# A change to a kernel

A Trainium2 kernel in raw Bass. Each change is traced through the code before it is run; then its result is given, and at the end why.

## The inputs

From the reference program:

~~~python
kernel_name = 'mk_macaron_d1_jaxref_r4_fb0402'
_drawn_inputs = setup_inputs
def setup_inputs(seed: int=0):
    np.random.seed(seed)
    _w = jnp.asarray
    def _L0_attn_setup():
        import jax, jax.numpy as jnp
        import numpy as np
        DIM_EMB = 256
        NUM_HEADS = 16
        DIM_HEAD = DIM_EMB // NUM_HEADS
        key = jax.random.key(seed)
        k1, k2, k3 = jax.random.split(key, 3)
        x = jax.random.normal(k1, (4, 512, DIM_EMB), dtype=jnp.float32)
        w_qkv = jax.random.normal(k2, (3 * NUM_HEADS * DIM_HEAD, DIM_EMB), dtype=jnp.float32) * DIM_EMB ** (-0.5)
        w_out = jax.random.normal(k3, (DIM_EMB, NUM_HEADS * DIM_HEAD), dtype=jnp.float32) * (NUM_HEADS * DIM_HEAD) ** (-0.5)
        return {'x': x, 'w_qkv': w_qkv, 'w_out': w_out}
    _L0_attn_in = _L0_attn_setup()
    def _L0_ffn_setup():
        import jax, jax.numpy as jnp
        import numpy as np
        BLOCK = 16
        _GRID = jnp.array([0.0, 0.5, 1.0, 1.5, 2.0, 3.0, 4.0, 6.0], dtype=jnp.float32)
        _MID = jnp.array([0.25, 0.75, 1.25, 1.75, 2.5, 3.5, 5.0], dtype=jnp.float32)
        def fp4_quant_dequant(x):
            shape = x.shape
            xb = x.reshape(shape[:-1] + (shape[-1] // BLOCK, BLOCK))
            scale = jnp.max(jnp.abs(xb), axis=-1, keepdims=True) / 6.0
            scale = jnp.maximum(scale, jnp.float32(1e-12))
            xn = xb / scale
            idx = jnp.searchsorted(_MID, jnp.abs(xn))
            q = _GRID[idx] * jnp.sign(xn) * scale
            return q.reshape(shape)
        def fp4_linear(x, w):
            xq = fp4_quant_dequant(x)
            wq = fp4_quant_dequant(w)
            return jnp.einsum('bsk,nk->bsn', xq, wq)
        key = jax.random.key(seed)
        k1, k2, k3, k4 = jax.random.split(key, 4)
        H, I = (256, 704)
        x = jax.random.normal(k1, (4, 1024, H), dtype=jnp.float32)
        w_gate = jax.random.normal(k2, (I, H), dtype=jnp.float32) * 0.02
        w_up = jax.random.normal(k3, (I, H), dtype=jnp.float32) * 0.02
        w_down = jax.random.normal(k4, (H, I), dtype=jnp.float32) * 0.02
        return {'x': x, 'w_gate': w_gate, 'w_up': w_up, 'w_down': w_down}
    _L0_ffn_in = _L0_ffn_setup()
    _d = {'L0_attn_x': _L0_attn_in['x'], 'L0_attn_w_qkv': _L0_attn_in['w_qkv'], 'L0_attn_w_out': _L0_attn_in['w_out'], 'L0_ffn_w_gate': _L0_ffn_in['w_gate'], 'L0_ffn_w_up': _L0_ffn_in['w_up'], 'L0_ffn_w_down': _L0_ffn_in['w_down']}
    _x0 = _d['L0_attn_x']
    _d['L0_attn_x'] = jax.random.normal(jax.random.fold_in(jax.random.key(seed), 1), (4, 2048, 256), dtype=_x0.dtype)
    del _x0
    return _d
def setup_inputs(seed=0):
    import zlib
    import numpy as np
    out = dict(_drawn_inputs(seed))
    spreads = {}
    factors = {}
    for name, (base, spread) in spreads.items():
        noise = np.random.default_rng([zlib.crc32(name.encode()), seed]).standard_normal(out[name].shape)
        drawn = base * np.exp(spread * noise) if base else spread * noise
        out[name] = jnp.asarray(drawn.astype(out[name].dtype))
    for name, factor in factors.items():
        out[name] = (out[name] * factor).astype(out[name].dtype)
    return out
~~~

## The kernel

This version passes the check below. Parts that the changes do not touch are left out, as marked.

~~~python
from contextlib import ExitStack
import numpy as np
import concourse.bass as bass
from concourse import mybir
ALU = mybir.AluOpType
ACT = mybir.ActivationFunctionType
AX = mybir.AxisListType
F32 = mybir.dt.float32
F16 = mybir.dt.float16
I32 = mybir.dt.int32
P = 128
D = 256
I = 704
H = 16
DH = 16
B, S = 4, 2048
KT = S // P
NT = B * KT
# ... lines 19 to 23 left out
HALF_ROWS = I - EVEN * P
EPS = 1e-5
CHUNK = 4
# ... lines 27 to 34 left out
def spread(scale, width):
    return scale.unsqueeze(2).broadcast_to([P, width // BLK, BLK])
def staged(eng, step, n, back, ahead, unroll=2):
    lo = -(-(back + 2) // unroll) * unroll
    hi = lo + (n - ahead - lo) // unroll * unroll
    for i in range(-ahead, lo):
        step(i, i % unroll, lambda k, i=i: 0 <= i + k < n)
    with eng.Fori(lo, hi - unroll + 1, unroll) as i:
        for u in range(unroll):
            step(i + u, u, lambda k: True)
    for i in range(hi, n + back):
        step(i, i % unroll, lambda k, i=i: 0 <= i + k < n)
def batches(eng, body):
    body(0)
    with eng.Fori(1, B) as b:
        body(b)
PARTS = 2
PAIRS = 3 * DH
NEG = 3
ROWS = NEG + PAIRS
MAX_ROW = 64
LOADS = 4
# ... lines 57 to 59 left out
GROUP = P // DH
OUT_MOVES = 8
def load_head(sp, m, Q, K, n, row, loaded, lo=0, hi=LOADS):
    q, k = (m.qk_parts[s].rearrange("a (g d) t -> a g d t", d=DH) for s in range(2))
    moves = ((Q, 0, 2, q[0:1, n].broadcast_to([2, DH, S])), (K, 0, 2, k[0:2, n]), (Q, 2, 1, q[1:2, n]), (K, 2, 1, k[0:1, n]))
    for to, at, times, ap in moves[lo:hi]:
        sp.dma_start(to[row + at * DH:row + (at + times) * DH, :], ap).then_inc(loaded, 16)
class Memory:
    def group(self, n):
        return self.first_group[:] if n == 0 else self.va[:, (n - 1) * S:n * S]
def store_head(sp, m, g):
    n, h = g // GROUP, g % GROUP
    rows = m.group(n)
    for c in range(4):
        sp.dma_start(rows[h * DH:(h + 1) * DH, c * 512:(c + 1) * 512], m.OT[32 * c:32 * c + DH, :]).then_inc(m.out_moved, 16)
        sp.dma_start(m.denom[h * DH + 4 * c:h * DH + 4 * (c + 1), :],
                     m.OT[32 * c + DH:32 * c + DH + 1, :].rearrange("o (j q) -> o j q", q=P)).then_inc(m.out_moved, 16)
def spread_denominators(sp, m, n):
    sp.wait_ge(m.denom_inverted, n + 1)
    sp.dma_start(m.denom_home.rearrange("h (p q) -> (h p) q", q=P), m.denom[:]).then_inc(m.denom_stored, 16)
    sp.wait_ge(m.denom_stored, 16 * (n + 1))
    if n > 0:
        sp.wait_ge(m.out_scaled, 4 * n)
    for h in range(GROUP):
        sp.dma_start(m.factor[h * DH:(h + 1) * DH, :], m.denom_home[h:h + 1, :].broadcast_to([DH, S])).then_inc(m.factor_loaded, 16)
# ... lines 85 to 96 stand in the diff
    with ExitStack() as ctx:
        def sb(name, shape, dt=F32):
            return ctx.enter_context(nc.sbuf_tensor(name, shape, dt))
        def sem(name):
            return ctx.enter_context(nc.semaphore(name))
        gu = sb("w_raw", [P, W1])[:]
        gu3 = gu.rearrange("p (r d) -> p r d", d=D)
        qkv_raw = sb("qkv_raw", [P, 6, D])
        out_raw = sb("out_raw", [P, KD, D])
        scaled = m.va[:, 0:W1]
        rounder = m.va[:, W1:2 * W1]
        NB = W1 // BLK
        W0 = I // P * D
        amax, scale, inv = (sb(n, [P, NB]) for n in ("w_amax", "w_scale", "w_inv"))
        ps = ctx.enter_context(nc.psum_tensor("w_ps", [P, 8, 512], F32))
        gate_loaded, up_loaded, proj_loaded = (sem(n) for n in ("gate_w_loaded", "up_w_loaded", "proj_w_loaded"))
        half = I - (I // P) * P
        full = I // P
        ident_zero, ident_ready = sem("ident_zero"), sem("ident_ready")
        dve_step = sem("w_dve_step")
        gu_quantised = sem("gate_up_quantised")
        turned, kept = sem("w_turned"), sem("w_kept")
        jobs = []
        for k in range(KD):
            for r in range(0, 6, 4):
                n = min(4, 6 - r)
                jobs.append(([qkv_raw[:, r + j, k * P:(k + 1) * P] for j in range(n)],
                             m.w_qkvT[:, k, r * P:(r + n) * P], P))
            jobs.append(([out_raw[:, j, k * P:(k + 1) * P] for j in range(KD)], m.w_outT[:, k, :], P))
        first_quantised = len(jobs)
        for k in range(KD):
            for r in range(0, GU, 4):
                n = min(4, GU - r)
                jobs.append(([gu3[:, r + j, k * P:(k + 1) * P] for j in range(n)],
                             m.w_guT[:, k, r * P:(r + n) * P], P))
        with nc.Block() as block:
            @block.sync
            def _(sp):
                def load_x(n):
                    lo, hi, loaded = m.x_pieces[n]
                    b = lo // KT
                    sp.dma_start(m.x[:, lo:hi, :], x[b].rearrange("(p k) d -> p k d", k=KT)[:, lo - b * KT:hi - b * KT, :]).then_inc(loaded, 16)
                sp.dma_start(gu3[:, 0:full, :], w_gate[0:full * P, :].rearrange("(r p) d -> p r d", p=P)).then_inc(gate_loaded, 16)
                load_x(0)
                sp.dma_start(gu3[0:half, full, :], w_gate[full * P:I, :]).then_inc(up_loaded, 16)
                sp.dma_start(gu3[half:P, full, :], w_up[0:half, :]).then_inc(up_loaded, 16)
                sp.dma_start(gu3[:, full + 1:GU, :], w_up[half:I, :].rearrange("(r p) d -> p r d", p=P)).then_inc(up_loaded, 16)
# ... lines 144 to 149 left out
            def _(pool):
# ... lines 151 to 157 left out
            def _(pe):
                pe.wait_ge(ident_ready, 2)
                pe.wait_ge(proj_loaded, 32)
                for j, (pieces, _, rows) in enumerate(jobs):
# ... lines 162 to 165 left out
                    for k, piece in enumerate(pieces):
                        last = nc.tensor.transpose(ps[0:rows, j % 8, k * P:(k + 1) * P], piece, m.ident[:])
                    last.then_inc(turned, 1)
            @block.scalar
            def _(act):
                for j, (pieces, to, rows) in enumerate(jobs):
# ... lines 172 to 174 left out
                    nc.scalar.copy(to, ps[0:rows, j % 8, 0:len(pieces) * P]).then_inc(kept, 1)
                norm.roots(act, 1, FIRST, KT)
            @block.vector
            def _(dve):
# ... lines 179 to 185 left out
                def quantise(lo, hi, quantised):
                    at = slice(lo // BLK, hi // BLK)
                    r, s, M = gu[:, lo:hi], scaled[:, lo:hi], rounder[:, lo:hi]
                    nc.vector.tensor_scalar(scale[:, at], amax[:, at], 1.0 / 6.0, TINY, ALU.mult, ALU.max).then_inc(dve_step, 1)
# ... lines 190 to 197 left out
                    nc.vector.tensor_tensor(blocks_of(r), blocks_of(s), spread(scale[:, at], hi - lo), ALU.mult).then_inc(quantised, 1)
                dve.wait_ge(gate_loaded, 16)
                largest(0, W0)
                _, _, x_loaded = m.x_pieces[0]
# ... lines 202 to 211 left out
                _, _, x_loaded = m.x_pieces[1]
# ... lines 213 to 218 left out
class FirstLead:
# ... lines 220 to 222 left out
    def __init__(self, nc, m, norm, ctx):
        self.nc, self.m = nc, m
        self.starts = {lo: loaded for lo, _, loaded in m.x_pieces[2:]}
        self.late = LateNorm(nc, m, norm, KT, 2, self.x_ready, True)
        self.dn_step, self.dn_quantised, self.dn_turned, self.dn_kept, self.half_copied = (
            ctx.enter_context(nc.semaphore(n)) for n in ("dn_w_step", "dn_quantised", "dn_w_turned", "dn_w_kept", "w_half_copied"))
        W = KD * I
        self.raw, self.scaled, self.rounder = m.dn_raw, m.va[:, 0:W], m.va[:, W:2 * W]
        self.amax, self.scale, self.inv = (m.va[:, 2 * W + k * (W // BLK):2 * W + (k + 1) * (W // BLK)] for k in range(3))
# ... lines 232 to 236 left out
    def chunks(self, job):
        return range(2 * job, min(2 * job + 2, PAIR))
    def rows(self, c):
# ... lines 240 to 262 left out
    def scalar_end(self, act, i):
        for job in range(*self.KEEPS.get(i, (0, 0))):
            act.wait_ge(self.dn_turned, job + 1)
            for k, c in enumerate(self.chunks(job)):
                rows = self.rows(c)
                self.nc.scalar.copy(self.m.w_dnT[0:rows, c, :], self.banks[job % 2][0:rows, k * D:(k + 1) * D]).then_inc(self.dn_kept, 1)
    def tensor(self, pe, step):
        step(-1)
    def turn_down(self, pe, i):
        dn3 = self.raw.rearrange("p (r i) -> p r i", i=I)
        for job in range(*self.TURNS[i]):
# ... lines 274 to 277 left out
            for k, c in enumerate(self.chunks(job)):
                rows = self.rows(c)
# ... lines 280 to 296 left out
        self.link(dve, nc.vector.tensor_reduce(self.amax, blocks_of(self.raw), AX.X, ALU.max, apply_absolute_value=True), 1)
# ... lines 298 to 326 left out
class Norm:
    VAR_STEPS, ALL_STEPS = 7, 12
    def __init__(self, nc, m, ctx, tag, home):
        self.nc, self.m = nc, m
        self.mean, self.diff, self.var, self.root, self.corr = (home[:, k * NT:(k + 1) * NT] for k in range(5))
        self.step, self.rooted, self.done, self.stats_in = (
            ctx.enter_context(nc.semaphore(f"{n}_{tag}")) for n in ("norm_step", "rooted", "normed", "stats_in"))
# ... lines 334 to 337 left out
        nc, at = self.nc, slice(lo, hi)
# ... lines 339 to 351 left out
        nc, at = self.nc, slice(lo, hi)
# ... lines 353 to 360 left out
class LateNorm:
    PER_STEP, START = 2, 2
    def __init__(self, nc, m, norm, second, counted, x_ready, first_rooted):
        self.nc, self.m, self.norm, self.x_ready = nc, m, norm, x_ready
        self.second, self.counted, self.first_rooted = second, counted, first_rooted
        middle = second + KT
        self.groups = {1: (second - (KT if second > KT else KT - FIRST), second, -1)}
        for n, lo, hi in ((2, second, middle), (3, middle, NT)):
            self.groups[n] = (lo, hi, self.START + (hi - 1 - second) // self.PER_STEP)
# ... lines 370 to 378 left out
        for n, (lo, hi, last) in self.groups.items():
# ... lines 380 to 384 left out
    def scalar(self, act, i):
        if i == -1 and not self.first_rooted:
            self.norm.roots(act, 1, *self.groups[1][0:2])
        for n in (2, 3):
            lo, hi, last = self.groups[n]
            if i == last + 1:
                self.norm.roots(act, n, lo, hi)
class NormAhead:
    LO, HI = 0, 3 * KT
    AMAX_AT, SCALES_AT = 36, 40
    def __init__(self, nc, m, norm, ctx, w_qkv, amax_home):
        self.nc, self.m, self.norm = nc, m, norm
        self.w_qkv, self.amax_home = w_qkv, amax_home
        self.raw_loaded, self.amax_ready, self.amax_stored, self.amax_spread, self.scale_step = (
            ctx.enter_context(nc.semaphore(n)) for n in ("qk_raw_loaded", "qk_amax_ready", "qk_amax_stored", "qk_amax_spread", "qk_scale_step"))
        home = m.va[:, 4 * S:5 * S]
        self.raw = home[:, 0:4 * D].rearrange("p (r d) -> p r d", d=D)
        self.spread = home[:, 4 * D:6 * D]
        small = home[:, 6 * D:]
        self.amax = small[:, 0:4]
        self.largest, self.power, self.factor = (small[:, 2 * H * k + 4:2 * H * (k + 1) + 4] for k in range(3))
# ... lines 406 to 411 left out
    def scales(self, dve, k):
# ... lines 413 to 432 left out
        if k > 6:
            c, a = (k - 7) // 2, (k - 7) % 2
            part = blocks_of(m.w_qkvT[:, c, a * D:(a + 1) * D])
# ... lines 436 to 456 left out
        last = nc.scalar.activation(m.y[:, j, :], m.x[:, t, :], ACT.Identity, bias=m.shift[:, t:t + 1], scale=m.rstd[:, t:t + 1])
    last.then_inc(m.y_ready, 1)
def ffn_phase(nc, m, tag, out, lead=None, tail=None):
    with ExitStack() as ctx:
        def sb(name, shape, dt=F32):
            return ctx.enter_context(nc.sbuf_tensor(f"{name}_{tag}", shape, dt))
        def sem(name):
            return ctx.enter_context(nc.semaphore(f"{name}_{tag}"))
        def bank(name, shape):
            return ctx.enter_context(nc.psum_tensor(f"{name}_{tag}", shape, F32))
# ... lines 467 to 495 left out
        AHEAD, TURN, DOWN, UPDATE = 4, 2, 3, 4
# ... lines 497 to 502 left out
        def half(tile, a):
            return tile[:, a * HW:(a + 1) * HW]
        def chunks(t):
# ... lines 506 to 510 left out
        with nc.Block() as block:
            @block.scalar
            def _(act):
# ... lines 514 to 560 left out
            def _(dve):
                def step(i, q, live):
                    here, z3, old = live(0), live(3), live(-UPDATE)
# ... lines 564 to 635 left out
            def _(pool):
# ... lines 637 to 658 left out
            def _(pe):
# ... lines 660 to 667 left out
                def down(t):
# ... lines 669 to 672 left out
                    for u in range(2 * odd):
                        rows = slice(u * HALF_ROWS, (u + 1) * HALF_ROWS)
# ... lines 675 to 730 left out
            def _(sp):
# ... lines 732 to 746 left out
NEG_STEPS, NEG_LOADS = 5, NEG
LEAD = 16
def head_slots(m):
    slots = m.w_ffn[:, 0:2 * S].bitcast(F16)
    Q = [slots[:, 2 * s * S:(2 * s + 1) * S] for s in range(2)]
    K = [slots[:, (2 * s + 1) * S:(2 * s + 2) * S] for s in range(2)]
# ... lines 753 to 763 left out
def load_neg_rows(sp, m, Q):
    for k in range(NEG):
        sp.dma_start(Q[k:k + 1, :].rearrange("o (t q) -> o t q", q=P),
                     m.neg_T[k * KT:(k + 1) * KT, :]).then_inc(m.neg_loaded, 16)
def store_parts(sp, m, s, i, parts):
    W, per_batch = CHUNK * P, KT // CHUNK
    b, cc = i // per_batch, i % per_batch
    for part in range(PARTS):
        rows = m.qk_parts[s, part].rearrange("(b f p) t -> b p f t", b=B, p=P)
        sp.dma_start(rows[b, :, :, cc * W:(cc + 1) * W], parts[part][:, 2 * s:2 * s + 2, :]).then_inc(m.parts_stored[i % 2], 16)
def project_phase(nc, m, norm):
# ... lines 775 to 782 left out
    Q, K = head_slots(m)
    with ExitStack() as ctx:
        def sb(name, shape, dt=F32):
            return ctx.enter_context(nc.sbuf_tensor(name, shape, dt))
        def sem(name):
            return ctx.enter_context(nc.semaphore(name))
# ... lines 789 to 791 left out
        parts = [[homes[PARTS * q + part].bitcast(F16).rearrange("p (f t) -> p f t", f=4) for part in range(PARTS)] for q in range(2)]
# ... lines 793 to 795 left out
        y_ready, y_turned, yT_kept = m.y_ready, sem("y_turned"), sem("yT_kept")
        qk_done, v_done, v_kept, high = sem("qk_done"), sem("v_done"), sem("v_kept"), sem("high_part")
# ... lines 798 to 802 left out
        duo_full, duo_used = sem("duo_full"), sem("duo_used")
        rows_set, zeros_set, neg_turned, neg_kept = sem("rows_of_ones_set"), sem("zeros_set"), sem("neg0_turned"), sem("neg0_kept")
        def duos(i):
            return range(first_duo[i], first_duo[i + 1])
        with nc.Block() as block:
            @block.scalar
            def _(act):
                def high_part(i, q):
                    if i >= 2:
                        act.wait_ge(parts_stored[q], i // 2 * (16 * STORES))
                    for n, (lo, hi) in enumerate(HALVES):
# ... lines 814 to 816 left out
                        nc.scalar.copy(parts[q][0][:, lo:hi], ps_qk[:, lo:hi]).then_inc(high, 1)
                for i in range(-1, NC):
# ... lines 819 to 823 left out
                    if 0 <= i + 1 < NC:
# ... lines 825 to 827 left out
                        nc.scalar.copy(yT[:, 1 - q], ps_T[:]).then_inc(yT_kept, 1)
# ... lines 829 to 840 left out
            def _(pe):
                M = slice(MAX_ROW, MAX_ROW + PAIRS)
                def duo(i, at):
                    if at == first_duo[i]:
                        pe.wait_ge(yT_kept, i + 2)
                    n, qt = at // (2 * KT), at % (2 * KT) // 2
                    pe.wait_ge(m.max_loaded[n], 16 * LOADS)
# ... lines 848 to 862 left out
                for i in range(-1, NC):
# ... lines 864 to 866 left out
                    if i >= 0:
# ... lines 868 to 870 left out
                        for f in range(4):
# ... lines 872 to 880 left out
                            if i == END and f == 2:
                                pe.wait_ge(m.neg_step, NEG_STEPS)
# ... lines 883 to 897 left out
            def _(dve):
# ... lines 899 to 902 left out
                norm.variance(dve, 1, 3 * KT, NT)
                def row_max(at):
                    dve.wait_ge(duo_full, at + 1)
                    nc.vector.tensor_reduce(m.mx.rearrange("p s t k -> p (s t k)")[:, at * 2:at * 2 + 2], ps_T[:],
                                            AX.X, ALU.max).then_inc(duo_used, 1)
                for i in range(NC):
# ... lines 909 to 911 left out
                    if i == END:
                        dve.wait_ge(duo_used, NDUOS)
                        nc.vector.tensor_reduce(m.neg, m.mx[:, 0], AX.X, ALU.max, negate=True).then_inc(m.neg_ready, 1)
                    for n, (lo, hi) in enumerate(HALVES):
                        dve.wait_ge(high, 2 * i + n + 1)
                        nc.vector.tensor_tensor(parts[q][1][:, lo:hi], ps_qk[:, lo:hi], parts[q][0][:, lo:hi], ALU.subtract).then_inc(low, 1)
                        if i == END and n == 0:
                            dve.wait_ge(neg_turned, 1)
                            nc.vector.tensor_copy(m.neg_T, ps_T[0:NEG * KT, 0].bitcast(F16)[:, 0:P]).then_inc(neg_kept, 1)
                    if i == ROOTS_AT:
                        norm.finish(dve, 1, 3 * KT, NT)
# ... lines 923 to 928 left out
            def _(pool):
                for s in range(2):
                    nc.gpsimd.memset(K[s][0:NEG, :], ONES).then_inc(rows_set, 1)
# ... lines 932 to 935 left out
            def _(sp):
                loads = {NC // B - 1: ((0, MAX_ROW, m.max_loaded[0], 0, LOADS),)}
                loads.update({i: ((1, MAX_ROW, m.max_loaded[1], i - 6, i - 5),) for i in range(6, 6 + LOADS)})
                loads.update({i: ((0, NEG, m.score_loaded[0], i - 10, i - 9),) for i in range(10, 10 + LOADS)})
                m.last_parts = parts[END % 2]
                for i in range(NC):
                    q, b, cc = i % 2, i // (NC // B), i % (NC // B)
                    for s in range(1 if i == END else 2):
                        sp.wait_ge(low, 2 * i + s + 1)
                        store_parts(sp, m, s, i, parts[q])
                    for n, row, loaded, lo, hi in loads.get(i, ()):
                        if n == 0 and row == MAX_ROW:
                            for u in range(2):
                                sp.wait_ge(parts_stored[u], 16 * STORES * NC // B // 2)
                        load_head(sp, m, Q[n], K[n], n, row, loaded, lo, hi)
                    if i == END - 1:
                        sp.wait_ge(neg_kept, 1)
                        load_neg_rows(sp, m, Q[0])
                sp.wait_ge(parts_stored[0], 16 * STORES * NC // 2)
def attend_phase(nc, m):
    NH = B * H
# ... lines 957 to 969 stand in the diff
        def sem(name):
            return ctx.enter_context(nc.semaphore(name))
# ... lines 972 to 1011 stand in the diff
                def neg_rows(n, s):
                    sp.wait_ge(neg_turned, n)
                    for b in range(4):
# ... lines 1015 to 1022 stand in the diff
                        if g + 1 < NH:
# ... lines 1024 to 1066 stand in the diff
                for h in range(H):
# ... lines 1068 to 1178 stand in the diff
    PER_BATCH = NG // B
    LASTG = B * H // GROUP - 1
    NORM_AFTER = PER_BATCH - 1
    STEP_AFTER = {12: -4, 15: -3, 18: -2, 23: -1}
    TURN_AFTER = 22
    def __init__(self, nc, m, norm, ctx):
        self.nc, self.m, self.norm = nc, m, norm
        self.y_done, self.x_done, self.w_loaded = (ctx.enter_context(nc.semaphore(n)) for n in ("y_done", "x2_done", "ffn_w_back"))
        self.late = LateNorm(nc, m, norm, 2 * KT, 2 * self.PER_BATCH, self.x_ready, False)
    def x_ready(self, dve, tile):
        if tile == 2 * KT:
            dve.wait_ge(self.x_done, self.NG)
    def take_banks(self, banks):
        self.banks = banks
    def bank(self, i):
        return self.banks[(i + 4) % len(self.banks)].rearrange("p (t d) -> p t d", t=self.G)
    def wait_norm(self, act, tile):
        self.late.wait_norm(act, tile)
    def wait_weights(self, pe):
# ... lines 1198 to 1209 left out
    def sync(self, sp):
        m = self.m
        store_head(sp, m, B * H - 1)
        sp.dma_start(m.w_ffn[:], m.w_ffn_home).then_inc(self.w_loaded, 16)
        spread_denominators(sp, m, self.LASTG)
    def gpsimd(self, pool, step):
        scale_group(self.nc, pool, self.m, self.LASTG)
        for i in range(-4, 0):
            step(i)
    def tensor(self, pe, step):
        nc, m = self.nc, self.m
        for i in range(self.NG):
            b = i // self.PER_BATCH
            if i == (B - 1) * self.PER_BATCH:
                pe.wait_ge(m.out_scaled, 4 * (self.LASTG + 1))
            if i >= len(self.banks):
                pe.wait_ge(self.x_done, i - len(self.banks) + 1)
            for t in range(self.G):
                tile = (i * self.G + t) % KT
                for k in range(KD):
                    last = nc.tensor.matmul(self.bank(i)[:, t, :], m.group(b * KD + k)[:, tile * P:(tile + 1) * P],
# ... lines 1231 to 1238 left out
    def vector(self, dve, step):
        nc, m, G = self.nc, self.m, self.G
        invert_denominators(nc, dve, m, self.LASTG)
        for i in range(self.NG):
            dve.wait_ge(self.y_done, i + 1)
            tiles = m.x[:, i * G:(i + 1) * G, :]
            nc.vector.tensor_tensor(tiles, self.bank(i), tiles, ALU.add).then_inc(self.x_done, 1)
# ... lines 1246 to 1256 left out
def program(nc, x, w_qkv, w_out, w_gate, w_up, w_down, out, qk_parts, w_ffn_home, denom_home, amax_home):
    with ExitStack() as ctx:
        def sb(name, shape, dt=F32):
            return ctx.enter_context(nc.sbuf_tensor(name, shape, dt))
        m = Memory()
        m.x = sb("x_res", [P, NT, D])
        m.va = sb("v_then_heads", [P, NT * D])[:]
        m.w_ffn = sb("w_ffn", [P, KD * 2 * I + PAIR * D])
# ... lines 1265 to 1275 left out
        m.max_loaded, m.score_loaded = ([ctx.enter_context(nc.semaphore(f"{n}{s}")) for s in range(2)] for n in ("max_loaded", "score_loaded"))
        m.qk_scaled = ctx.enter_context(nc.semaphore("qk_scaled"))
        m.exp_scale = sb("exp_scale", [P, H])
        m.low_part = ctx.enter_context(nc.semaphore("low_part"))
        m.parts_stored = [ctx.enter_context(nc.semaphore(f"parts_stored{q}")) for q in range(2)]
        m.neg_ready, m.neg_step, m.neg_loaded = (ctx.enter_context(nc.semaphore(n)) for n in ("neg_ready", "neg_step", "neg_loaded"))
        small = m.w_ffn[:, 2 * S:]
        m.neg_scaled, m.shrink = (small[:, 2 * P + k * KT:2 * P + (k + 1) * KT] for k in range(2))
        m.neg, m.neg_rest, m.zeros = (small[:, k * KT:(k + 1) * KT] for k in range(3))
# ... lines 1285 to 1289 left out
        m.x_pieces = [(lo, hi, ctx.enter_context(nc.semaphore(f"x_loaded{lo}"))) for lo, hi in zip(pieces, pieces[1:])]
# ... lines 1291 to 1301 left out
        m.first_group, m.factor = (sb(n, [P, S]) for n in ("first_group", "factor"))
        m.mx = m.stats[:].rearrange("p t s -> p (t s)")[:, 0:3 * 4 * KT].rearrange("p (s t k) -> p s t k", s=3, k=4)
        project_phase(nc, m, norm)
        y_and_norm.close()
        m.o_kept, m.out_moved, m.denom_inverted, m.denom_stored, m.factor_loaded, m.out_scaled = (
            ctx.enter_context(nc.semaphore(n))
# ... lines 1308 to 1311 left out
def kernel(**inputs):
# ... lines 1313 to 1316 left out
    for name in INS:
        a = np.ascontiguousarray(inputs[name])
        arrays[f"in_{name}"] = a
        args.append(nc.dram_tensor(f"in_{name}", a.shape, mybir.dt.from_np(a.dtype), kind="ExternalInput").ap())
    out = nc.dram_tensor("out", (B, S, D), F32, kind="ExternalOutput").ap()
    qk_parts = nc.dram_tensor("qk_parts_dram", (2, PARTS, B * H * DH, S), F16, kind="Internal").ap()
    w_ffn_home = nc.dram_tensor("w_ffn_dram", (P, KD * 2 * I + PAIR * D), F32, kind="Internal").ap()
    denom_home = nc.dram_tensor("denom_dram", (GROUP, S), F32, kind="Internal").ap()
    amax_home = nc.dram_tensor("qk_amax_dram", (1, 2 * D), F32, kind="Internal").ap()
# ... lines 1326 to 1328 left out
~~~

## The check

Each version is built for the chip and then run in the instruction-level simulator with its race detector on. The run must end, and the outputs must be finite and agree with the reference within bounds. A version can fail by a data race, a semaphore race, a deadlock, NaN or inf, wrong values, a read of memory that it has not written, or a refusal by the build. The simulator fills memory that was never written with NaN and refuses most reads of bytes that still belong to an earlier tile.

## Change 1, to the kernel above

~~~diff
--- before.py
+++ after.py
@@ -85,12 +85,13 @@
 def invert_denominators(nc, dve, m, n):
     dve.wait_ge(m.out_moved, (n + 1) * GROUP * OUT_MOVES * 16)
     nc.vector.reciprocal(m.denom[:], m.denom[:]).then_inc(m.denom_inverted, 1)
+def scale_part(nc, pool, m, n, c):
+    pool.wait_ge(m.factor_loaded, (n + 1) * GROUP * 16)
+    part = m.group(n)[:, c * 512:(c + 1) * 512]
+    nc.gpsimd.tensor_tensor(part, part, m.factor[:, c * 512:(c + 1) * 512], ALU.mult).then_inc(m.out_scaled, 1)
 def scale_group(nc, pool, m, n):
-    rows = m.group(n)
-    pool.wait_ge(m.factor_loaded, (n + 1) * GROUP * 16)
     for c in range(4):
-        part = rows[:, c * 512:(c + 1) * 512]
-        nc.gpsimd.tensor_tensor(part, part, m.factor[:, c * 512:(c + 1) * 512], ALU.mult).then_inc(m.out_scaled, 1)
+        scale_part(nc, pool, m, n, c)
 def weights_phase(nc, m, x, w_qkv, w_out, w_gate, w_up, w_down, norm):
     GU = 2 * I // P
     W1 = GU * D
@@ -957,13 +958,39 @@
     SLOTS = 3
     UNITS = 64
     HALF = S // 2
+    RING = 3
     STRIP = P
-    RING = 3
-    FILLS = UNITS
-    MAX_AT = 11
-    TURN_AT = 12
-    INVERT_AT = 6
-    ORDER = ((True, 0), (False, 0), (True, 1), (False, 1), (False, 2), (True, 2), (False, 3), (True, 3))
+    PROBS = 6
+    LAG = 2
+    PAIRS_OF_TILES = KT // 2
+    NEG_AT, TURN_AT = (6, 2), (6, 6)
+    INVERT_AT = 3
+    KEEP_AT = 3
+    EVICT_AT = 1
+    EVICTED = 2
+    HALVINGS = (256, 128)
+    TREE_STEPS = 3 * len(HALVINGS)
+    REDUCE_AT = 2
+    FIRST_ORDER = "SMSMVEMSSMMSMSVSMS"
+    ORDER = "SMSMVMSESMSSMMVMSS"
+    def order_of(p):
+        return FIRST_ORDER if p == 0 else ORDER
+    plan, reducers = [], [0, 0]
+    order_of_units = []
+    for g in range(NH):
+        for p in range(PAIRS_OF_TILES):
+            row = []
+            for i, kind in enumerate(c for c in order_of(p) if c in "ME"):
+                k = LEAD + 8 * p + i
+                head, k = (g + 1, k) if k < UNITS else (g + 2, k - UNITS)
+                if head < NH:
+                    evicted = int(kind == "E")
+                    row.append((i, len(order_of_units), head, k, reducers[evicted], evicted))
+                    order_of_units.append((reducers[evicted], evicted))
+                    reducers[evicted] += 1
+            plan.append(row)
+    def units_of(g, p):
+        return plan[g * PAIRS_OF_TILES + p]
     with ExitStack() as ctx:
         def sb(name, shape, dt=F32):
             return ctx.enter_context(nc.sbuf_tensor(name, shape, dt))
@@ -972,40 +999,24 @@
         Q, K = head_slots(m)
         M = slice(MAX_ROW, MAX_ROW + PAIRS)
         V = [m.w_qkvT[:].rearrange("p k f -> p (k f)").rearrange("p (s t c) -> p s t c", s=SLOTS, c=32)[:, s] for s in range(SLOTS)]
-        probs = sb("probs", [P, 4, HALF])
+        probs = sb("probs", [P, PROBS, HALF])
+        evictions = [m.w_ffn[:, 2 * S + 512 * (e + 1):2 * S + 512 * (e + 2)] for e in range(EVICTED)]
         mx = m.mx
         ps_s = ctx.enter_context(nc.psum_tensor("ps_s", [P, 2, HALF], F32))
         ps_o = ctx.enter_context(nc.psum_tensor("ps_o", [P, 512], F32))
         ps_b = ctx.enter_context(nc.psum_tensor("ps_b", [P, RING, 512], F32))
         max_loaded, score_loaded = m.max_loaded, m.score_loaded
         v_ready = sem("v_ready")
-        bank_full, bank_free = sem("bank_full"), sem("bank_free")
+        bank_full, bank_reduced, bank_evicted = sem("bank_full"), sem("bank_reduced"), sem("bank_evicted")
+        tree_step, evicted_reduced = sem("tree_step"), sem("evicted_reduced")
         neg_ready, neg_step, neg_loaded = m.neg_ready, m.neg_step, m.neg_loaded
         neg_turned = sem("neg_turned")
         FIRST_LOADS, ROW_LOADS = 16 * NEG_LOADS, 16 * 8
         HEAD_LOADS = 16 * LOADS
         scored, exped, pv_done = sem("scored"), sem("exped"), sem("pv_done")
         o_kept = m.o_kept
-        def heads(eng, body, tail):
-            for g in range(NH):
-                body(g, g % SLOTS)
-            tail()
-        FILLS_AHEAD = 0
-        def fills_before(g):
-            if not isinstance(g, int) or g < NH - 1:
-                return g * FILLS + FILLS_AHEAD
-            return g * FILLS + FILLS_AHEAD - LEAD
-        class Ring:
-            def __init__(self, start, phase):
-                self.n, self.bank = start, phase % RING
-            def next(self):
-                at = self.n, self.bank
-                self.n, self.bank = self.n + 1, (self.bank + 1) % RING
-                return at
-        def ring_of(g):
-            return Ring(fills_before(g), fills_before(g))
-        def known(g, at_least):
-            return not isinstance(g, int) or g >= at_least
+        def units_before(head, evicted):
+            return sum(1 for row in plan for _, _, h, _, _, e in row if h <= head and e == evicted)
         with nc.Block() as block:
             @block.sync
             def _(sp):
@@ -1015,8 +1026,14 @@
                         for k, count in ((0, 2), (2, 1)):
                             to = Q[s][k:k + count, :].rearrange("k (t b r) -> k b t r", b=4, r=32)
                             sp.dma_start(to[:, b], m.neg_turned[32 * b:32 * b + count * KT, 16 * k:16 * k + 32]).then_inc(neg_loaded, 16)
-                def body(g, s):
-                    if known(g, 1):
+                chunks = NT // CHUNK
+                sp.wait_ge(m.low_part, 2 * chunks)
+                store_parts(sp, m, 1, chunks - 1, m.last_parts)
+                load_head(sp, m, Q[1], K[1], 1, NEG, score_loaded[1])
+                sp.wait_ge(neg_ready, 1)
+                load_head(sp, m, Q[0], K[0], 2, MAX_ROW, max_loaded[0])
+                for g in range(NH):
+                    if g >= 1:
                         sp.wait_ge(scored, g * 2 * KT)
                         if g + 2 < NH:
                             load_head(sp, m, Q[g % 2], K[g % 2], g + 2, MAX_ROW, max_loaded[g % 2])
@@ -1024,43 +1041,55 @@
                             load_head(sp, m, Q[(g + 1) % 2], K[(g + 1) % 2], g + 1, NEG, score_loaded[(g + 1) % 2])
                     if g == 1:
                         sp.wait_ge(m.parts_stored[1], 16 * 2 * PARTS * NT // CHUNK // 2)
-                    if known(g, 1):
+                    if g >= 1:
                         sp.wait_ge(o_kept, g)
                         store_head(sp, m, g - 1)
-                    if known(g, 1) and g % GROUP == 0:
+                    if g >= 1 and g % GROUP == 0:
                         spread_denominators(sp, m, g // GROUP - 1)
-                    if not isinstance(g, int) or g + 1 < NH:
+                    if g + 1 < NH:
                         neg_rows(g + 1, (g + 1) % 2)
-                chunks = NT // CHUNK
-                sp.wait_ge(m.low_part, 2 * chunks)
-                store_parts(sp, m, 1, chunks - 1, m.last_parts)
-                load_head(sp, m, Q[1], K[1], 1, NEG, score_loaded[1])
-                sp.wait_ge(neg_ready, 1)
-                load_head(sp, m, Q[0], K[0], 2, MAX_ROW, max_loaded[0])
-                heads(sp, body, lambda: None)
             @block.gpsimd
             def _(pool):
-                def keep(n, s):
+                def keep(n):
+                    s = n % SLOTS
                     nc.gpsimd.tensor_copy(V[s][:, :, 0:DH], m.va.rearrange("p (g k d) -> p g k d", k=KT, d=DH)[:, n]).then_inc(v_ready, 1)
                 def minus_max(n):
-                    if known(n, 2):
+                    if n >= 2:
                         pool.wait_ge(neg_turned, n - 1)
                     split_minus_max(nc, pool, m, n)
-                def body(g, s):
-                    if known(g, 1) and (not isinstance(g, int) or g + 2 < NH):
-                        pool.wait_ge(pv_done, g * KT)
-                        keep(g + 2, (s + 2) % SLOTS)
-                    if g > 1 and g % GROUP == 1:
-                        scale_group(nc, pool, m, g // GROUP - 1)
-                    if not isinstance(g, int) or g + 1 < NH:
-                        pool.wait_ge(neg_step, (g + 1) * NEG_STEPS)
-                        minus_max(g + 1)
+                def tree(e):
+                    at = evictions[e % EVICTED]
+                    pool.wait_ge(bank_evicted, e + 1)
+                    for n, width in enumerate(HALVINGS):
+                        one, other = at[:, 0:width], at[:, width:2 * width]
+                        step = e * TREE_STEPS + 3 * n
+                        nc.gpsimd.tensor_tensor(one, one, other, ALU.subtract).then_inc(tree_step, 1)
+                        pool.wait_ge(tree_step, step + 1)
+                        nc.gpsimd.tensor_scalar(one, one, 0.0, None, ALU.max).then_inc(tree_step, 1)
+                        pool.wait_ge(tree_step, step + 2)
+                        nc.gpsimd.tensor_tensor(one, one, other, ALU.add).then_inc(tree_step, 1)
+                        if width > HALVINGS[-1]:
+                            pool.wait_ge(tree_step, step + 3)
+                def trees(g, p):
+                    for _, _, _, _, e, evicted in units_of(g, p):
+                        if evicted:
+                            tree(e)
                 for s in range(SLOTS):
                     nc.gpsimd.memset(V[s][:, :, DH:DH + 1], 1.0)
                     nc.gpsimd.memset(V[s][:, :, DH + 1:], 0.0)
-                    keep(s, s)
+                    keep(s)
                     pool.wait_ge(v_ready, s + 1)
-                heads(pool, body, lambda: None)
+                for g in range(NH):
+                    for p in range(PAIRS_OF_TILES):
+                        if p == NEG_AT[0] and g + 1 < NH:
+                            pool.wait_ge(neg_step, (g + 1) * NEG_STEPS)
+                            minus_max(g + 1)
+                        trees(g, p)
+                        if p == 0 and g >= 1 and g + 2 < NH:
+                            pool.wait_ge(pv_done, g * KT)
+                            keep(g + 2)
+                        if g > 1 and g % GROUP == 1 and 1 <= p <= 4:
+                            scale_part(nc, pool, m, g // GROUP - 1, p - 1)
             @block.scalar
             def _(act):
                 head_scale = [nc.scalar.alloc_register(f"exp_scale{h}") for h in range(H)]
@@ -1068,111 +1097,125 @@
                     nc.scalar.reg_load(head_scale[h], m.exp_scale[0:1, h:h + 1].bitcast(I32))
                 def keep_o(g):
                     act.wait_ge(pv_done, g * KT)
-                    if known(g, 2):
+                    if g >= 2:
                         act.wait_ge(m.out_moved, (g - 1) * OUT_MOVES * 16)
                     nc.scalar.copy(m.OT[:], ps_o[:]).then_inc(o_kept, 1)
-                def body(g, s):
-                    for kt in range(KT):
-                        for half in range(2):
-                            act.wait_ge(scored, g * 2 * KT + 2 * kt + half + 1)
-                            if known(g, 1) or kt >= 2:
-                                act.wait_ge(pv_done, g * KT + kt - 1)
-                            nc.scalar.activation(probs[:, (2 * kt + half) % 4, :], ps_s[:, half, :], ACT.Exp,
+                def evict(n, e):
+                    act.wait_ge(bank_full, n + 1)
+                    if e >= EVICTED:
+                        act.wait_ge(evicted_reduced, e - EVICTED + 1)
+                    nc.scalar.copy(evictions[e % EVICTED], ps_b[:, n % RING, :]).then_inc(bank_evicted, 1)
+                for g in range(NH):
+                    for p in range(PAIRS_OF_TILES):
+                        for j in range(4):
+                            if j == EVICT_AT:
+                                for _, n, _, _, e, evicted in units_of(g, p):
+                                    if evicted:
+                                        evict(n, e)
+                            if p == 0 and j == KEEP_AT and g >= 1:
+                                keep_o(g)
+                            at = g * KT + 2 * p + j // 2
+                            act.wait_ge(scored, 2 * at + j % 2 + 1)
+                            if at >= PROBS // 2:
+                                act.wait_ge(pv_done, at - PROBS // 2 + 1)
+                            nc.scalar.activation(probs[:, (2 * at + j % 2) % PROBS, :], ps_s[:, j % 2, :], ACT.Exp,
                                                  scale=head_scale[g % H]).then_inc(exped, 1)
-                        if kt == 0 and known(g, 1):
-                            keep_o(g)
-                heads(act, body, lambda: keep_o(NH))
+                keep_o(NH)
             @block.vector
             def _(dve):
-                def unit(ring, s, k):
-                    n, bank = ring.next()
+                def unit(n, head, k):
                     dve.wait_ge(bank_full, n + 1)
-                    nc.vector.tensor_reduce(mx[:, s, k // 4, bass.ds(k % 4, 1)], ps_b[:, bank, :], AX.X, ALU.max).then_inc(bank_free, 1)
-                def minus_max(ring, n, s):
-                    dve.wait_ge(bank_free, ring.n)
+                    nc.vector.tensor_reduce(mx[:, head % SLOTS, k // 4, k % 4:k % 4 + 1], ps_b[:, n % RING, :], AX.X, ALU.max).then_inc(bank_reduced, 1)
+                def reduce_evicted(g, p):
+                    for _, _, head, k, e, evicted in units_of(g, p):
+                        if evicted:
+                            dve.wait_ge(tree_step, (e + 1) * TREE_STEPS)
+                            nc.vector.tensor_reduce(mx[:, head % SLOTS, k // 4, k % 4:k % 4 + 1], evictions[e % EVICTED][:, 0:HALVINGS[-1]],
+                                                    AX.X, ALU.max).then_inc(evicted_reduced, 1)
+                def minus_max(n):
+                    dve.wait_ge(bank_reduced, units_before(n, 0))
+                    if units_before(n, 1):
+                        dve.wait_ge(evicted_reduced, units_before(n, 1))
                     dve.wait_ge(neg_step, n * NEG_STEPS)
-                    nc.vector.tensor_reduce(m.neg, mx[:, s], AX.X, ALU.max, negate=True).then_inc(neg_ready, 1)
+                    nc.vector.tensor_reduce(m.neg, mx[:, n % SLOTS], AX.X, ALU.max, negate=True).then_inc(neg_ready, 1)
                 def turn_neg(n):
                     dve.wait_ge(neg_step, (n + 1) * NEG_STEPS)
-                    if known(n, 2):
+                    if n >= 2:
                         dve.wait_ge(neg_loaded, FIRST_LOADS + (n - 1) * ROW_LOADS)
                     nc.vector.transpose(m.neg_turned, m.neg_padded[:, 0:P // 2]).then_inc(neg_turned, 1)
-                def body(g, s):
-                    ring = ring_of(g)
-                    more, more2 = (not isinstance(g, int) or g + d < NH for d in (1, 2))
-                    for kt in range(KT):
-                        for j in range(4):
-                            k = LEAD + 4 * kt + j
-                            if k < UNITS and more:
-                                unit(ring, (s + 1) % SLOTS, k)
-                            if k >= UNITS and more2:
-                                unit(ring, (s + 2) % SLOTS, k - UNITS)
-                            if kt == TURN_AT and j == 1 and more:
+                for g in range(NH):
+                    for p in range(PAIRS_OF_TILES):
+                        if p == INVERT_AT and g >= 1 and g % GROUP == 0:
+                            invert_denominators(nc, dve, m, g // GROUP - 1)
+                        here = {i: unit_at for i, *unit_at in units_of(g, p)}
+                        for i in range(8):
+                            if i in here:
+                                n, head, k, _, evicted = here[i]
+                                if not evicted:
+                                    unit(n, head, k)
+                            if i == REDUCE_AT and (g, p) > (0, 0):
+                                reduce_evicted(*((g, p - 1) if p > 0 else (g - 1, PAIRS_OF_TILES - 1)))
+                            if (p, i) == NEG_AT and g + 1 < NH:
+                                minus_max(g + 1)
+                            if (p, i) == TURN_AT and g + 1 < NH:
                                 turn_neg(g + 1)
-                        if kt == INVERT_AT and known(g, 1) and g % GROUP == 0:
-                            invert_denominators(nc, dve, m, g // GROUP - 1)
-                        if kt == MAX_AT and more:
-                            minus_max(ring, g + 1, (s + 1) % SLOTS)
-                heads(dve, body, lambda: None)
             @block.tensor
             def _(pe):
-                def take(ring):
-                    n, bank = ring.next()
-                    if not isinstance(n, int) or n >= RING:
-                        pe.wait_ge(bank_free, n - RING + 1)
-                    return bank
-                def unit(ring, n, k):
-                    s = n % 2
-                    if k == (0 if known(n, 2) else LEAD):
-                        pe.wait_ge(max_loaded[s], HEAD_LOADS * (n // 2 + 1))
+                def unit(n, head, k):
+                    s = head % 2
+                    if k == (LEAD if head == 1 else 0):
+                        pe.wait_ge(max_loaded[s], HEAD_LOADS * (head // 2 + 1))
+                    if n >= RING:
+                        place, evicted = order_of_units[n - RING]
+                        pe.wait_ge(bank_evicted if evicted else bank_reduced, place + 1)
                     qt, kb = k // 4, k % 4
-                    bank = take(ring)
                     for j in range(0, P, STRIP):
-                        last = nc.tensor.matmul(ps_b[j:j + STRIP, bank, :], Q[s][M, qt * P + j:qt * P + j + STRIP],
+                        last = nc.tensor.matmul(ps_b[j:j + STRIP, n % RING, :], Q[s][M, qt * P + j:qt * P + j + STRIP],
                                                 K[s][M, kb * 512:(kb + 1) * 512], start=True, stop=True)
                     last.then_inc(bank_full, 1)
-                def values(g, s, kt):
-                    pe.wait_ge(exped, g * 2 * KT + 2 * kt + 2)
-                    if kt == 0:
-                        pe.wait_ge(v_ready, g + 1)
-                        if known(g, 1):
-                            pe.wait_ge(o_kept, g)
+                def score(g, kt, c):
+                    slot, half, at = g % 2, c // 2, g * KT + kt
+                    if kt == 0 and c == 0:
+                        pe.wait_ge(score_loaded[slot], HEAD_LOADS * (g // 2 + 1))
+                        pe.wait_ge(neg_loaded, FIRST_LOADS + g * ROW_LOADS)
+                    if c % 2 == 0 and at >= 1:
+                        pe.wait_ge(exped, 2 * at + half - 1)
+                    for j in range(0, P, STRIP):
+                        last = nc.tensor.matmul(ps_s[j:j + STRIP, half, (c % 2) * 512:(c % 2 + 1) * 512],
+                                                K[slot][0:ROWS, kt * P + j:kt * P + j + STRIP],
+                                                Q[slot][0:ROWS, c * 512:(c + 1) * 512], start=True, stop=True)
+                    if c % 2:
+                        last.then_inc(scored, 1)
+                def values(at):
+                    pe.wait_ge(exped, 2 * at + 2)
+                    if at % KT == 0:
+                        pe.wait_ge(v_ready, at // KT + 1)
+                        pe.wait_ge(o_kept, at // KT)
                     for c in range(4):
-                        last = nc.tensor.matmul(ps_o[32 * c:32 * c + 32, :], V[s][:, kt, :],
-                                                probs[:, (2 * kt + c // 2) % 4, (c % 2) * 512:(c % 2 + 1) * 512],
-                                                start=(kt == 0), stop=(kt == KT - 1))
+                        last = nc.tensor.matmul(ps_o[32 * c:32 * c + 32, :], V[at // KT % SLOTS][:, at % KT, :],
+                                                probs[:, (2 * at + c // 2) % PROBS, c % 2 * 512:(c % 2 + 1) * 512],
+                                                start=(at % KT == 0), stop=(at % KT == KT - 1))
                     last.then_inc(pv_done, 1)
-                def body(g, s):
-                    ring = ring_of(g)
-                    more, more2 = (not isinstance(g, int) or g + d < NH for d in (1, 2))
-                    slot = g % 2
-                    pe.wait_ge(score_loaded[slot], HEAD_LOADS * (g // 2 + 1))
-                    pe.wait_ge(neg_loaded, FIRST_LOADS + g * ROW_LOADS)
-                    for kt in range(KT):
-                        for maxima, c in ORDER:
-                            if maxima:
-                                k = LEAD + 4 * kt + c
-                                if k < UNITS and more:
-                                    unit(ring, g + 1, k)
-                                if k >= UNITS and more2:
-                                    unit(ring, g + 2, k - UNITS)
-                                continue
-                            half = c // 2
-                            if c % 2 == 0 and (known(g, 1) or kt >= 1):
-                                pe.wait_ge(exped, g * 2 * KT + 2 * kt + half - 1)
-                            for j in range(0, P, STRIP):
-                                last = nc.tensor.matmul(ps_s[j:j + STRIP, half, (c % 2) * 512:(c % 2 + 1) * 512],
-                                                        K[slot][0:ROWS, kt * P + j:kt * P + j + STRIP],
-                                                        Q[slot][0:ROWS, c * 512:(c + 1) * 512], start=True, stop=True)
-                            if c % 2:
-                                last.then_inc(scored, 1)
-                        if kt > 0:
-                            values(g, s, kt - 1)
-                        elif known(g, 1):
-                            values(g - 1, (s + 2) % SLOTS, KT - 1)
-                def tail():
-                    values(NH - 1, (NH - 1) % SLOTS, KT - 1)
-                heads(pe, body, tail)
+                for g in range(NH):
+                    for p in range(PAIRS_OF_TILES):
+                        here = {i: unit_at for i, *unit_at in units_of(g, p)}
+                        scores = units = products = 0
+                        for token in order_of(p):
+                            if token == "S":
+                                score(g, 2 * p + scores // 4, scores % 4)
+                                scores += 1
+                            elif token in "ME":
+                                if units in here:
+                                    n, head, k, _, _ = here[units]
+                                    unit(n, head, k)
+                                units += 1
+                            else:
+                                at = g * KT + 2 * p - LAG + products
+                                if at >= 0:
+                                    values(at)
+                                products += 1
+                for at in range(NH * KT - LAG, NH * KT):
+                    values(at)
 class Merge:
     G = 2
     NG = NT // G
~~~

### Trace

1. The hunks in order.
 - `scale_part` is split out of `scale_group`; it touches `factor_loaded`, `m.factor`, `m.group(n)` and `out_scaled`.
 - A static `plan` replaces `Ring` and `known`. It numbers units n, with separate ordinals for reduced ("M") and evicted ("E") units.
 - `probs` grows from 4 to 6 half slots. Two `evictions` buffers are placed in `m.w_ffn`, and `bank_free` becomes `bank_reduced`, `bank_evicted`, `tree_step` and `evicted_reduced`.
 - SP keeps its preamble and runs a plain loop.
 - Pool gains `tree`, and its keep and scaling work moves to chosen pairs.
 - ACT gains `evict`.
 - DVE gains `reduce_evicted`.
 - PE follows the token strings, with values lagging by two tiles.

2. Token counts. `FIRST_ORDER` "SMSMVEMSSMMSMSVSMS" has 8 S, 8 M/E and 2 V; its E has index 2. `ORDER` "SMSMVMSESMSSMMVMSS" has 8 S, 8 M/E and 2 V; its E has index 3. So each pair has 8 scores (two tiles of four), 8 units and 2 values. `k = LEAD + 8 * p + i` gives k=16..63 of head g+1 in p=0..5 and k=0..15 of head g+2 in p=6,7. Head 1 starts at 16, matching the 16 units done in the project phase. Every unpack matches the six-field row or its five-field tail. The plan is complete.

3. Where do the evictions lie? `2 * S + 512 * (e + 1)` gives columns 4608..5120 and 5120..5632. `w_ffn` is `KD * 2 * I + PAIR * D` wide. The printed views `neg_scaled, shrink` reach 4096+288=4384, so PAIR=6 (4352) is ruled out; PAIR=11 gives 5632, the exact end of the second buffer. The definition of `PAIR`, and the placement of `neg_padded`, `neg_turned` and `neg_T`, are left out. The printed small views stay below 4608.

4. Could `m.last_parts` still be draining from those columns? The homes are left out. Each is 4·512 fp16, or 1024 fp32 columns, so four total 4096, the size of `first_group` and `factor`, which are allocated directly before `project_phase`. The wait on `m.parts_stored[1]` stands at g==1 directly before `store_head` first writes `first_group`, which fits that placement. Nothing printed puts them in the upper `w_ffn`.

5. Ring of PSUM banks. Unit n waits for unit n-3 through `bank_evicted if evicted else bank_reduced, place + 1`. At g=0,p=0, unit 5 waits for unit 2, the E, so for `bank_evicted` 1. ACT reaches that after exp 0 (`scored` 1, from PE's third token) and `bank_full` 3. PE has issued unit 2 by its sixth token, so nothing circles. ps_s takes 4 banks, ps_o 1 and ps_b 3, making 8. The evicting ACT and the reducing DVE hold different banks, and PE rewrites a bank only after its own release, so the bank-collision rule in the Trainium skill's PSUM page is respected.

6. A middle pair, g=0,p=2. The evict is e=2, and ACT waits for `evicted_reduced` 1. DVE gives that at (0,1), i=2, after `tree_step` 6. Pool makes those steps from `bank_evicted` 1. E there is PE token 8. Before it, c2 of tile 4 needs `exped` 8, all from the preceding pairs, and unit index 2 needs the preceding index 7 reduced. DVE blocks at `REDUCE_AT` only after reducing index 2, so E, which needs index 0, can issue. Index 6 needs the eviction and index 7 needs index 4 reduced; the latter follows once Pool's older tree ends.

7. Do the tree's in-place steps race? Each step increments `tree_step`, and the next waits for step+1, step+2 and step+3. After width 256, the wait precedes width 128's read of the new columns 0..255. The last add gives (e+1)·6, exactly DVE's wait. Slot reuse waits for `evicted_reduced`, which follows DVE's read and, through `tree_step`, Pool's. Operands are SBUF fp32 on Pool, and PSUM is read only by ACT, PE's write apart. max(a-b,0)+b differs from the true maximum by rounding only; the value is a softmax shift, so this changes little.

8. Maximum per head. At (6,2) DVE calls `reduce_evicted(g,5)` before `minus_max(g+1)` in the same trip. For n=1, evicted units number 6 (p=0..5), and `evicted_reduced` is then 6. For n=2 the count is 6+2+6=14, also reached. Pool runs `trees(g,5)` before its p=6 split, so the split's need of the new negative maximum does not block that tree. `turn_neg` at (6,6) waits for Pool's split, which needs nothing later from DVE.

9. Exp and values. Exp of tile `at` writes slots (2·at+half)%6 and waits for `pv_done` at-2, so values(at-3), the prior user, are done. Tile 3 waits for 1: values(0) sits at PE's fifth token of p=1, before tile 3's scores. PE's rewrite of ps_s waits for `exped` 2·at+half-1, which is exactly the preceding tile's same half.

10. Head boundary. At g, p=0, values 16g-2 and 16g-1 run. ACT's `keep_o(g)` before j=3 waits for `pv_done` 16g, given by PE token 15. ACT's j=2 needs only 16g-1. PE token 16 needs `exped` 32g+2, from j=0 and j=1, both before the keep. values(16g) at p=1 waits for `o_kept` g before clearing ps_o. The tail does tiles 1022 and 1023, then `keep_o(64)`. No cycle appears.

11. Pool's relocated work. `keep(g+2)` overwrites slot (g-1)%3 after `pv_done` 16g, when head g-1 is finished. `scale_part` runs at p=1..4 for heads 9, 17, ..., 57, four increments each; 28 results precede Merge's last four. SP's `spread_denominators` at head 8k needs DVE's invert at p=3, which needs stores SP issued earlier in that iteration. It comes before Pool's wait in the next head.

12. SP loads. Max rows for g+2 replace head g's after `scored` 32g; all units of head g precede the last score of head g-1 on PE, and the Trainium skill's TensorE page says matmuls complete in order. `LEAD if head == 1 else 0` places the `max_loaded` wait at the first unit of every head.

13. Space. `probs` grows by 8192 B. Visible sum: 65536+65536+22528+6144+2048+16384+24576 = 202752 B. `m.y` with OT and denom, ident, stats and small tables add about 7 KB, assuming hidden shapes, giving roughly 210000 against about 212,800 B. Several shapes are left out, so the margin remains a small risk.

14. The riskiest new access is ACT's rewrite of an eviction buffer while Pool and DVE use it; `act.wait_ge(evicted_reduced, e - EVICTED + 1)` closes it. Hidden placement in `w_ffn` and the space margin are the remaining doubts. No visible fault was found, and the forecast is a pass.

Verdict before the run: it passes the check (chance of passing: 83 in 100).

### Result

The version passed the check. It also gave the right result on a Trainium2 chip.

## Why change 1 passed

A near version failed with a data race:

~~~text
PsumBankConflict: PSUM bank conflict (core 0): PE WRITE(ps_o) and the earlier PE WRITE(ps_o) both use PSUM bank 4, partitions 0-31, and nothing orders them: the earlier instruction is PE instruction #1982 and engine PE is only synchronized with PE instructions through #1961. PSUM collision: two Tensor Engine matmuls from different row tiles (stationary operands at SBUF partitions 64 and 0, tiling mode 64x32) write the same PSUM bank quadrant (partitions 0-31 and 0-31) without ordering. The PE array runs different row tiles of one tiling mode concurrently; on trn2 this is NRT error 1004 (PSUM_COLLISION) at 4 or more fp32 columns per matmul and silently wrong sums at 1-2 columns.
[cut]
~~~

From that version to this one:

~~~diff
--- before.py
+++ after.py
@@ -960,18 +960,18 @@
     HALF = S // 2
     RING = 3
-    STRIP = 32
+    STRIP = P
     PROBS = 6
     LAG = 2
     PAIRS_OF_TILES = KT // 2
-    NEG_AT, TURN_AT = (6, 3), (7, 0)
+    NEG_AT, TURN_AT = (6, 2), (6, 6)
     INVERT_AT = 3
     KEEP_AT = 3
-    EVICT_AT = 2
+    EVICT_AT = 1
     EVICTED = 2
     HALVINGS = (256, 128)
     TREE_STEPS = 3 * len(HALVINGS)
-    REDUCE_AT = 3
-    FIRST_ORDER = "SuSuSMSlMMlESuuSMllMSMSM"
-    ORDER = "SuSMuSSMlMlESuSMSuSMlMlM"
+    REDUCE_AT = 2
+    FIRST_ORDER = "SMSMVEMSSMMSMSVSMS"
+    ORDER = "SMSMVMSESMSSMMVMSS"
     def order_of(p):
         return FIRST_ORDER if p == 0 else ORDER
@@ -1187,30 +1187,18 @@
                     if c % 2:
                         last.then_inc(scored, 1)
-                def values_ready(at):
+                def values(at):
                     pe.wait_ge(exped, 2 * at + 2)
                     if at % KT == 0:
                         pe.wait_ge(v_ready, at // KT + 1)
                         pe.wait_ge(o_kept, at // KT)
-                def product(at, c, rows, lo, hi, start, stop):
-                    return nc.tensor.matmul(ps_o[32 * c:32 * c + 32, lo:hi], V[at // KT % SLOTS][rows, at % KT, :],
-                                            probs[rows, (2 * at + c // 2) % PROBS, c % 2 * 512 + lo:c % 2 * 512 + hi], start=start, stop=stop)
-                def values_part(at, part):
-                    upper, a = part < 2, part % 2
-                    if part == 0:
-                        values_ready(at)
-                    rows = slice(P // 2, P) if upper else slice(0, P // 2)
                     for c in range(4):
-                        last = product(at, c, rows, 256 * a, 256 * (a + 1), at % KT == 0 and part == 0, at % KT == KT - 1 and part == 3)
-                    if part == 3:
-                        last.then_inc(pv_done, 1)
-                def values(at):
-                    values_ready(at)
-                    for c in range(4):
-                        last = product(at, c, slice(0, P), 0, 512, at % KT == 0, at % KT == KT - 1)
+                        last = nc.tensor.matmul(ps_o[32 * c:32 * c + 32, :], V[at // KT % SLOTS][:, at % KT, :],
+                                                probs[:, (2 * at + c // 2) % PROBS, c % 2 * 512:(c % 2 + 1) * 512],
+                                                start=(at % KT == 0), stop=(at % KT == KT - 1))
                     last.then_inc(pv_done, 1)
                 for g in range(NH):
                     for p in range(PAIRS_OF_TILES):
                         here = {i: unit_at for i, *unit_at in units_of(g, p)}
-                        scores = units = parts = 0
+                        scores = units = products = 0
                         for token in order_of(p):
                             if token == "S":
@@ -1223,10 +1211,8 @@
                                 units += 1
                             else:
-                                at = g * KT + 2 * p - LAG + parts // 4
-                                if at >= 0 and here:
-                                    values_part(at, parts % 4)
-                                elif at >= 0 and parts % 4 == 3:
+                                at = g * KT + 2 * p - LAG + products
+                                if at >= 0:
                                     values(at)
-                                parts += 1
+                                products += 1
                 for at in range(NH * KT - LAG, NH * KT):
                     values(at)
~~~

The place that the near version broke is `ps_o`, accumulated by PE alone with no semaphore between consecutive products. In the near version `values_part` split the contraction: `rows = slice(P // 2, P) if upper else slice(0, P // 2)`. Products on partitions 64–127 and 0–63 then wrote the same 32 output partitions of `ps_o`. Its message names this: stationary operands at partitions 64 and 0, mode 64x32, bank 4, partitions 0-31, with the earlier write PE #1982 and PE synchronized only through #1961. Stationary operands at 64 and 0 in one 64-row mode are an upper and a lower part; which tile and column half they belong to, the ids do not say.

The version here takes `V[at // KT % SLOTS][:, at % KT, :]` and `probs[:, ...]`, all 128 partitions, so products into one quadrant share a single row tile. The four `c` outputs are different column tiles on disjoint partitions.

The deciding rule stands in the message and in the Trainium skill's PSUM page: different row tiles of one tiling mode may not write one bank quadrant unordered. Scores (rows from 0) and maxima (rows from 64) are different row tiles too, but write `ps_s` and `ps_b`, separate tensors filling 4 and 3 banks.

The eviction ring is kept by `act.wait_ge(evicted_reduced, e - EVICTED + 1)` and `tree_step`; removing either is not run.

The trace in hindsight. Steps 5 to 10 decided it: the waits and counts recount correctly. Step 5 treats bank collisions only between PE, ACT and DVE; no step asks whether two PE row tiles share a bank quadrant, the near version's fault.

One false statement, if read for all of PSUM, is in step 7: "PSUM is read only by ACT". DVE's `unit` also reads `ps_b[:, n % RING, :]`; of the units in `ps_b`, only the evicted ones are ACT's alone.

Steps 3 and 4 rest on left-out placements (`PAIR`, `neg_padded`, `homes`), and step 13 on hidden shapes. The pass settles that the build found space and that no fault in placement was reported; the chip run gave the right result.

To carry over. When matmuls accumulating into one PSUM bank quadrant are split or joined along the contraction partitions, compare the start partitions of their stationary operands: different row tiles of one tiling mode need separate bank quadrants or an ordering between them.
